# A change to a kernel

A Trainium2 kernel in raw Bass. Each change is traced through the code before it is run; then its result is given, and at the end why.

## The inputs

The reference program's inputs, by name, type and shape:

~~~text
L0_attn_x: float32 [2, 1024, 256]
L0_attn_weight_qkv: float32 [3072, 256]
L0_attn_weight_proj: float32 [256, 2048]
L0_ffn_SU_ug: float32 [256]
L0_ffn_SU_dp: float32 [1024]
L0_ffn_Wscale_ug: float32 [2048]
L0_ffn_Wscale_dp: float32 [256]
L0_ffn_W_up: float32 [1024, 256]
L0_ffn_W_gate: float32 [1024, 256]
L0_ffn_W_down: float32 [256, 1024]
L0_c: float32 [2, 256]
L0_wmod: float32 [256, 1536]
~~~

## The kernel

This version passes the check below. Parts that the changes do not touch are left out, as marked.

~~~python
import numpy as np
import concourse.bass as bass
from concourse import mybir
from contextlib import ExitStack
F32 = mybir.dt.float32
F32R = mybir.dt.float32r
BF16 = mybir.dt.bfloat16
ALU = mybir.AluOpType
ACT = mybir.ActivationFunctionType
AX = mybir.AxisListType
P = 128
B, SEQ, HID = 2, 1024, 256
NKV, QPG, D = 4, 4, 128
INTER = 1024
KH = HID // P
NT = SEQ // P
NM = INTER // P
CH = 512
CT = CH // P
NC_B = SEQ // CH
LP = 2
NP = NT // LP
GW = (QPG + 2) * D
SCALE = float(D) ** -0.5
EPS = 1e-5
MASKED = -1e30
STEPS = [NT - 1 - s for s in range(NT)]
UNITS = [(i, j) for i in STEPS for j in range(i + 1)]
NU = len(UNITS)
LAST = {i: max(n for n, u in enumerate(UNITS) if u[0] == i) for i in STEPS}
SA, CA, GA, SB, CB, GB = range(6)
SCORES_AT = {7: (0, 2, 6, 8), 6: (0, 2, 4, 8), 5: (0, 2, 4, 6), 4: (0, 0, 0, 0), 3: (0, 0, 0, 0), 2: (0, 0, 0, 0), 1: (0, 0, 0, 0)}
PROJECT_AT = 1
KEEP = 1
# ... lines 35 to 40 left out
    def values(n):
        out.append(("V", n, 0))
        i, j = UNITS[n]
        if i < STEPS[0] and j == min(PROJECT_AT, i):
            out.append(("Y", i + 1, 0))
# ... lines 46 to 53 left out
WALK = walk()
PIECES = [0, 1, 4, 5, 2, 3]
FIRST = [("P", 0), ("P", 1), ("G", 0), ("P", 2), ("G", 1), ("D", 0), ("P", 3), ("G", 2), ("D", 1), ("P", 4), ("G", 3),
         ("D", 2), ("P", 5), ("G", 4), ("D", 3), ("L", 0), ("G", 5), ("D", 4), ("L", 1), ("G", 6), ("D", 5), ("L", 2),
         ("G", 7), ("L", 3), ("D", 6)]
def halves(i):
    n = (i + 1) * P
    return (2, n // 2) if n > CH else (1, n)
def build(nc, x_in, wqkv, wproj, wmod, c_cols, wug, wdn, su_ug, su_dp, ws_ug, ws_dp, ident_in, mask_in, had_in, out):
    ctx = ExitStack()
    with ctx:
        def sb(name, shape, dt=F32):
            return ctx.enter_context(nc.sbuf_tensor(name, shape, dt))
        def sem(name):
            return ctx.enter_context(nc.semaphore(name))
        x = sb("x", [P, B * NT, HID])
        h_hi = sb("h_hi", [P, KH, B * SEQ], F32R)
        h_lo = sb("h_lo", [P, KH, B * SEQ], F32R)
# ... lines 72 to 84 left out
        w_lo = sb("w_lo", [P, KH, GW], F32R)
        wp_raw = sb("wp_raw", [P, QPG, HID])
        wp_hi = sb("wp_hi", [P, QPG, HID], F32R)
        wp_lo = sb("wp_lo", [P, QPG, HID], F32R)
        raw_down = sb("raw_down", [P, NM * HID])
        had_r = [sb(f"had_r{n}", [P, 2 * P], F32R)[:, :] for n in range(2)]
        ga_row = sb("ga_row", [P, B, HID])
        cols = sb("cols", [P, 6, KH, B])
        ident = sb("ident", [P, P])
        ident_b = sb("ident_b", [P, P], BF16)
# ... lines 95 to 97 left out
        rinv = sb("rinv", [P, 2, QPG])
        xhat0 = sb("xhat", [P, LP, HID])
        h320 = sb("h32", [P, KH, LP * P])
        stats = sb("stats", [P, 2, LP, 6])
# ... lines 102 to 109 left out
        sc = sb("sc", [P, 4, KH, B])
        scb = sb("scb", [P, KH, B, P])
        flat = prob[:, :, :, :].rearrange("p a h n -> p (a h n)")
        def part(start, *shape):
            size = int(np.prod(shape))
            names = "abcd"[:len(shape)]
            return flat[:, start:start + size].rearrange(
                f"p ({' '.join(names)}) -> p {' '.join(names)}", **dict(zip(names, shape)))
        vt = prob[:, 1, 0, :]
        xhat = [xhat0, part(0, LP, HID)]
        h32 = [h320, part(512, KH, LP * P)]
        wmod_sb = part(1024, KH, 6 * HID)
        mask_f = part(5120, 1, P)
        guard_a, guard_b = part(5248, B, HID), part(5760, B, HID)
        had_f = part(6272, 2, 2 * P)
        raw = [prob[:, n // 2, n % 2 * 2:n % 2 * 2 + 2, CH:2 * CH] for n in range(4)]
        raw += [raw_down[:, n * KH * CH:(n + 1) * KH * CH].rearrange("p (k n) -> p k n", k=KH) for n in range(2)]
        raw_dn = raw_down[:, :].rearrange("p (a k o n) -> p a k o n", a=2, k=KH, o=2)
        sum_dn, dif_dn = part(1024, 2, KH, HID), part(2048, 2, KH, HID)
        g32, silu, yt = (prob[:, n // 2, n % 2 * 2:n % 2 * 2 + 2, 0:CH] for n in range(3))
        o_out = prob[:, 1, 2, :].rearrange("p (t n) -> p t n", t=CT)
        raw_hi = [w_hi[:, :, 0:CH], o_hi[:, :, :]]
        raw_lo = [w_lo[:, :, 0:CH], o_lo[:, :, :]]
        wu_hi = q_hi[:, :, :].rearrange("p (k b) n -> p k (b n)", k=KH)
        wu_lo = q_lo[:, :, :].rearrange("p (k b) n -> p k (b n)", k=KH)
        wd_hi = [a[:, :].rearrange("p (m n) -> p m n", m=4) for a in (k_hi, k_lo)]
        wd_lo = [a[:, :, :].rearrange("p m d -> p (m d)").rearrange("p (m n) -> p m n", m=4) for a in (v_hi, v_lo)]
        g_hi, g_lo = pt_hi, pt_lo
        psum = [ctx.enter_context(nc.psum_tensor(f"ps{n}", [P, 2 * CH], F32)) for n in range(4)]
        S = [psum[0], psum[1]]
        T = [psum[2][:, 0:CH], psum[2][:, CH:2 * CH]]
        X = [psum[3][:, 0:CH], psum[3][:, CH:2 * CH]]
        O = [X[s % 2] for s in range(NT - 1)] + [psum[1][:, CH:2 * CH]]
        x_in_s = [sem(f"x_loaded{c}") for c in range(NC_B)] + [sem("x_loaded_rest")]
        c_s, ident_s, small_s = sem("c_loaded"), sem("ident_loaded"), sem("small_loaded")
        wmod_s = [sem(f"wmod_loaded{n}") for n in range(2)]
        wraw_s = sem("w_raw_loaded")
        wpraw_s = sem("wp_raw_loaded")
        consts = sem("constants_made")
        silu_e = sem("mod_exp")
        silu_c = sem("mod_silu")
        mod_mm = sem("mod_multiplied")
        mod_ok, gate_ok = sem("mod_ready"), sem("gate_ready")
        dve_self = sem("dve_self")
        pool_self = sem("pool_self")
        dve_gate, act_gate, pool_gate = sem("dve_gate"), sem("act_gate"), sem("pool_gate")
        ln = [{k: sem(f"ln{r}_{k}") for k in ("stats", "aggr", "vare", "rstd", "xhat", "tr", "h32", "hi", "lo")} for r in range(3)]
        LN_SLOTS = [2, 1, 1]
        qkv_done, qkv_hi, qkv_lo = sem("qkv_done"), sem("qkv_hi"), sem("qkv_lo")
        vt_done, vtr_done, v_hi_s, v_lo_s = sem("vt_done"), sem("vtr_done"), sem("v_hi_done"), sem("v_lo_done")
        s_done, max_done, exp_done = sem("scores_done"), sem("max_done"), sem("exp_done")
        rinv_done, prob_done = sem("rinv_done"), sem("prob_done")
        t_done, pth_done, ptl_done = sem("transposed"), sem("pt_hi_done"), sem("pt_lo_done")
        pv_done, oh_done, ol_done = sem("pv_done"), sem("o_hi_done"), sem("o_lo_done")
        y_done, add_done = sem("y_done"), sem("x_added")
        w_ready, wp_ready = sem("w_ready"), sem("wp_ready")
        raw_s = [sem(f"raw_loaded{n}") for n in range(5)]
        had_s, fly_s = sem("had_loaded"), sem("butterflies")
        rhi_s, rlo_s, fmm_s, fhi_s, wf_ok = (sem("raw_hi_done"), sem("raw_lo_done"), sem("hadamard_done"),
                                             sem("wf_hi"), sem("wf_ready"))
        rlo0_s, rhi1_s = sem("raw_lo_first_done"), sem("raw_hi_second_done")
        gu_s, silu_s, g32_s, ghi_s, g_ok = sem("gate_up_done"), sem("silu_done"), sem("g32_done"), sem("g_hi_done"), sem("g_ready")
        dn_s, yt_s, ytr_s, fin_s, out_s = sem("down_done"), sem("yt_done"), sem("y_transposed"), sem("out_ready"), sem("out_stored")
        PER_PE = {qkv_done: 12, vtr_done: 2, s_done: 32, t_done: NU, pv_done: NU, y_done: NT}
        PER_ACT = {qkv_hi: 10, vt_done: 2, v_hi_s: 2, exp_done: 32, pth_done: NU, oh_done: NT}
        PER_DVE = {qkv_lo: 10, v_lo_s: 2, max_done: 32, rinv_done: 32, ptl_done: NU, ol_done: NT, add_done: NT}
        PER_POOL = {prob_done: 32}
        per = {s.name: n for d in (PER_PE, PER_ACT, PER_DVE, PER_POOL) for s, n in d.items()}
        TURNS = B * NKV
        def this(s, t, k):
            return (t + 1) * per[s.name] + k
        CHUNKS = [("v", 0, 0), ("v", 0, 1), ("k", 0, 0), ("k", 0, 1)]
        CHUNKS += [("q", h, 1) for h in range(QPG)] + [("q", h, 0) for h in range(QPG)]
        def bank(c):
            return psum[c // 2][:, c % 2 * CH:(c % 2 + 1) * CH] if c < 4 else X[c % 2]
        def score_banks(i, h):
            at = 0 if halves(i)[0] == 2 else h // 2 * CH
            return S[h % 2][:, at:at + halves(i)[0] * CH]
        def ln_step(r, b, g, slot):
            if r == 1:
                return b * NKV + g, b * -NT + g * LP + NT, b * -1 + 1, b
            n = g * LN_SLOTS[r] + slot
            return n, r // 2 * NT + n * LP, r // 2, r // 2
        W = [X if n == 1 else T for n in range(len(PIECES))]
        def ln_bank(r, g, slot):
            return T[g % 2] if r == 2 else T[slot]
        block = ctx.enter_context(nc.Block())
        @block.sync
        def _(sp):
            sp.sem_inc(out_s, 16)
            def load_x(c):
                sp.dma_start(x[:, c * CT:(c + 1) * CT, :],
                             x_in[c * CT:(c + 1) * CT, :, :].rearrange("t p n -> p t n")).then_inc(x_in_s[min(c, NC_B)], 16)
            def load_wmod(n):
                part_n = slice((0, 2, 6)[n] * HID, (0, 2, 6)[n + 1] * HID)
                sp.dma_start(wmod_sb[:, :, part_n], wmod[:, part_n].rearrange("(k p) n -> p k n", p=P)).then_inc(wmod_s[n], 16)
            sp.dma_start(sc[:, 0, :, :], c_cols).then_inc(c_s, 16)
            load_x(0)
            load_wmod(0)
            load_x(1)
            sp.dma_start(w_raw[:, :, :], wqkv[0, :, :].rearrange("p (k n) -> p k n", k=KH)).then_inc(wraw_s, 16)
            load_wmod(1)
            load_x(2)
            load_x(3)
            sp.dma_start(had_f, had_in.rearrange("p (a n) -> p a n", a=2)).then_inc(had_s, 16)
            sp.dma_start(raw_down[:, :], wdn).then_inc(raw_s[4], 16)
            with sp.Fori(0, B) as b:
                with sp.Fori(0, NKV) as g:
                    t = b * NKV + g
                    sp.wait_ge(wp_ready, t + 1)
                    sp.dma_start(wp_raw[:, :, :],
                                 wproj[bass.ds(g, 1), :, :].rearrange("a p (h n) -> p (a h) n", h=QPG)).then_inc(wpraw_s, 16)
                    sp.wait_ge(w_ready, t + 1)
                    sp.dma_start(w_raw[:, :, :],
                                 wqkv[bass.ds(g + 1, 1), :, :].rearrange("a p (k n) -> p (a k) n", k=KH)).then_inc(wraw_s, 16)
            wide = sum(i + 1 for i in STEPS if i >= CT)
            sp.wait_ge(t_done, this(t_done, TURNS - 1, wide))
            for n in range(4):
                sp.dma_start(raw[n], wug[n, :, :].rearrange("p (k n) -> p k n", k=KH)).then_inc(raw_s[n], 16)
            with sp.Fori(0, B * NC_B) as c:
                sp.wait_ge(fin_s, (c + 2) * 2)
                sp.dma_start(out[bass.ds(c * CT, CT), :, :].rearrange("t p n -> p t n"), o_out).then_inc(out_s, 16)
            sp.wait_ge(out_s, 16 * (B * NC_B + 1))
        @block.gpsimd
        def _(pool):
            g_ = nc.gpsimd
            pool.sem_inc(prob_done, per["prob_done"])
            pool.sem_inc(wp_ready, 1)
            g_.memset(mhalf[:, :], -0.5).then_inc(pool_self, 1)
            link = [1]
            def ln_rstd(r, b, g, slot):
                n = ln_step(r, b, g, slot)[0]
                pool.wait_ge(ln[r]["vare"], n + 1)
                g_.tensor_tensor(rstd[:, slot, :], vare[:, slot, :], mhalf[:, :], ALU.pow).then_inc(ln[r]["rstd"], 1)
            def ln_low(r, b, g, slot):
                n, block, _, _ = ln_step(r, b, g, slot)
                pool.wait_ge(ln[r]["hi"], n + LN_SLOTS[r] + 1)
                at = bass.ds(block * P, LP * P)
                g_.tensor_tensor(h_lo[:, :, at], h32[slot][:, :, :], h_hi[:, :, at].bitcast(F32), ALU.subtract).then_inc(ln[r]["lo"], 1)
            def split_w():
                g_.tensor_scalar(w_hi[:, :, :], w_raw[:, :, :], 1.0, 1.0, ALU.mult, ALU.mult).then_inc(pool_self, 1)
            for r, slots in enumerate(LN_SLOTS):
                pool.sem_inc(ln[r]["lo"], slots)
            pool.wait_ge(pool_self, 1)
            for slot in range(2):
                ln_rstd(0, 0, 0, slot)
            pool.wait_ge(wraw_s, 16)
            split_w()
            for slot in range(2):
                ln_rstd(0, 0, 1, slot)
            for g in range(NP // 2):
                for slot in range(2):
                    ln_low(0, 0, g, slot)
            pool.wait_ge(raw_s[4], 16)
            pool.wait_ge(mod_mm, 2)
            a = raw_dn
            g_.tensor_tensor(sum_dn, a[:, :, :, 0, :], a[:, :, :, 1, :], ALU.add)
            g_.tensor_tensor(dif_dn, a[:, :, :, 0, :], a[:, :, :, 1, :], ALU.subtract).then_inc(fly_s, 1)
            pool.wait_ge(fly_s, 1)
            for one, z in enumerate((sum_dn, dif_dn)):
                g_.tensor_tensor(a[:, 0, :, one, :], z[:, 0, :, :], z[:, 1, :, :], ALU.add)
                last = g_.tensor_tensor(a[:, 1, :, one, :], z[:, 0, :, :], z[:, 1, :, :], ALU.subtract)
            last.then_inc(fly_s, 1)
            pool.wait_ge(fly_s, 2)
            pool.wait_ge(gate_ok, 1)
            with pool.Fori(0, B) as b:
                with pool.Fori(0, NKV) as g:
                    t = b * NKV + g
                    ln_rstd(1, b, g, 0)
                    pool.wait_ge(wpraw_s, (t + 1) * 16)
                    g_.tensor_tensor(wp_raw[:, :, :], wp_raw[:, :, :],
                                     ga_row[:, bass.ds(b, 1), :].to_broadcast([P, QPG, HID]), ALU.mult).then_inc(pool_self, 1)
                    pool.wait_ge(y_done, this(y_done, t, 0))
                    pool.wait_ge(pool_self, t * 3 + 3)
                    pool.sem_inc(pool_gate, 1)
                    g_.tensor_scalar(wp_hi[:, :, :], wp_raw[:, :, :], 1.0, 1.0, ALU.mult, ALU.mult).then_inc(pool_self, 1)
                    pool.wait_ge(pool_self, t * 3 + 4)
                    g_.tensor_tensor(wp_lo[:, :, :], wp_raw[:, :, :], wp_hi[:, :, :].bitcast(F32), ALU.subtract).then_inc(wp_ready, 1)
                    ln_low(1, b, g, 0)
                    for s, i in enumerate(STEPS):
                        for h in range(QPG):
                            e = QPG * s + h
# ... lines 292 to 303 left out
            def raw_high(n):
                if n >= 2:
                    pool.wait_ge(fmm_s, (n - 1) * KH)
                g_.tensor_scalar(raw_hi[n % 2], raw[PIECES[n]], 1.0, 1.0, ALU.mult, ALU.mult).then_inc(rhi_s, 1)
# ... lines 308 to 321 left out
        def _(act):
# ... lines 323 to 337 left out
            def ln_modulate(r, b, g, slot):
# ... lines 339 to 345 left out
                for k in range(KH):
                    for to in (h32[slot][:, k, :], h_hi[:, k, at])[:2 if r == 1 else 1]:
                        last = a_.activation(to, ln_bank(r, g, slot)[:, k * LP * P:(k + 1) * LP * P], ACT.Identity,
                                             scale=cols[:, bass.ds(gain, 1), k, bass.ds(batch, 1)].rearrange("p a b -> p (a b)"),
                                             bias=cols[:, bass.ds(shift, 1), k, bass.ds(batch, 1)].rearrange("p a b -> p (a b)"))
                last.then_inc(ln[r]["hi" if r == 1 else "h32"], 1)
            act.wait_ge(mod_ok, 1)
# ... lines 353 to 359 left out
                    def v_high():
                        for n in range(2):
                            act.wait_ge(vtr_done, this(vtr_done, t, n + 1))
                            a_.activation(v_hi[:, 4 * n:4 * n + 4, :].rearrange("p j d -> p (j d)"), T[n],
                                          ACT.Copy).then_inc(v_hi_s, 1)
                    def chunk(c):
                        what, h, half = CHUNKS[c]
                        act.wait_ge(qkv_done, this(qkv_done, t, c + 1))
                        span = slice(half * CH, (half + 1) * CH)
                        if what == "v":
                            a_.activation(vt[:, span], bank(c), ACT.Copy).then_inc(vt_done, 1)
                        elif what == "k":
                            a_.activation(k_hi[:, span], bank(c), ACT.Copy).then_inc(qkv_hi, 1)
                        else:
                            a_.activation(q_hi[:, h, span], bank(c), ACT.Copy, scale=SCALE).then_inc(qkv_hi, 1)
                    waiting = []
                    def exps():
                        while waiting:
                            i, h = waiting.pop(0)
                            s = NT - 1 - i
                            nb, w = halves(i)
                            act.wait_ge(max_done, this(max_done, t, QPG * s + h + 1))
                            a_.activation(prob[:, s % 2, h, 0:nb * w].rearrange("p (a n) -> p a n", a=nb),
                                          score_banks(i, h).rearrange("p (a n) -> p a n", a=nb)[:, :, 0:w],
                                          ACT.Exp, bias=nmax[:, s % 2, h:h + 1],
                                          accum_out=rsum[:, s % 2, h:h + 1]).then_inc(exp_done, 1)
# ... lines 386 to 408 left out
            def weights_high(n):
                piece = PIECES[n]
                for k in range(KH):
# ... lines 412 to 415 left out
                    else:
                        for one in range(2):
                            m = 2 * (piece - 4) + one
                            last = a_.activation(wd_hi[k][:, m, :], W[n][k][:, one * HID:(one + 1) * HID],
                                                 ACT.Identity, scale=su_d[:, 4 * k + m:4 * k + m + 1])
                        last.then_inc(fhi_s, 1)
            def gate(c, m):
                act.wait_ge(g32_s, c * NM + m + 1)
                act.wait_ge(gu_s, c * NM + m + 1)
                a_.activation(silu[:, m % 2, :], S[m % 2][:, 0:CH], ACT.Silu,
                              scale=ws_u[:, NM + m:NM + m + 1]).then_inc(silu_s, 1)
            def down_out(c):
                act.wait_ge(ytr_s, c * KH + KH)
                for k in range(KH):
                    act.wait_ge(dn_s, c * KH + k + 1)
                    act.sem_inc(act_gate, 1)
                    a_.activation(yt[:, k, :], X[k], ACT.Identity,
                                  scale=cols[:, GB, k, bass.ds(c // NC_B, 1)]).then_inc(yt_s, 1)
            for what, n in FIRST:
                if what == "P":
                    weights_high(n)
                if what == "G":
                    gate(0, n)
                if what == "L":
                    ln_modulate(2, 0, n, 0)
            with act.Fori(1, B * NC_B) as c:
                gate(c, 0)
                down_out(c - 1)
                for m in range(1, NM):
                    gate(c, m)
            down_out(B * NC_B - 1)
        @block.vector
        def _(dve):
            v_ = nc.vector
            for s, n in PER_DVE.items():
                dve.sem_inc(s, n)
            dve.sem_inc(g32_s, 2)
            dve.sem_inc(fin_s, 2)
            count = [0]
            def link(ins):
                count[0] += 1
                ins.then_inc(dve_self, 1)
                dve.wait_ge(dve_self, count[0])
            dve.wait_ge(silu_e, 1)
            link(v_.tensor_scalar(sc[:, 2, :, :], sc[:, 1, :, :], 1.0, None, ALU.add))
            link(v_.reciprocal(sc[:, 3, :, :], sc[:, 2, :, :]))
            link(v_.tensor_tensor(sc[:, 1, :, :], sc[:, 0, :, :], sc[:, 3, :, :], ALU.mult))
            v_.tensor_copy(scb[:, :, :, :], sc[:, 1, :, :].unsqueeze(3).to_broadcast([P, KH, B, P])).then_inc(silu_c, 1)
            def guard(dst, tmp1, tmp2):
                link(v_.scalar_tensor_tensor(tmp1, dst, -1.0, dst, ALU.mult, ALU.max))
                link(v_.tensor_scalar(tmp1, tmp1, 0.25, None, ALU.max))
                link(v_.tensor_scalar(tmp2, dst, 0.0, 2.0, ALU.is_ge, ALU.mult))
                return v_.scalar_tensor_tensor(dst, tmp2, -1.0, tmp1, ALU.add, ALU.mult)
            def ln_front(r, b, g, slot):
                s = ln[r]
                n, block, _, _ = ln_step(r, b, g, slot)
                for j in range(LP):
                    last = v_.bn_stats(stats[:, slot, j, :], x[:, bass.ds(block + j, 1), :].rearrange("p a n -> p (a n)"))
                last.then_inc(s["stats"], 1)
                dve.wait_ge(s["stats"], n + 1)
                dve.sem_inc(dve_gate, 1)
                for j in range(LP):
                    last = v_.bn_aggr(mv[:, slot, j, :], stats[:, slot, j, :])
                last.then_inc(s["aggr"], 1)
                dve.wait_ge(s["aggr"], n + 1)
                v_.tensor_scalar(vare[:, slot, :], mv[:, slot, :, 1], EPS, None, ALU.add).then_inc(s["vare"], 1)
            def ln_normalise(r, b, g, slot):
                s = ln[r]
                n, block, _, _ = ln_step(r, b, g, slot)
                dve.wait_ge(s["tr"], n + 1)
                dve.wait_ge(s["rstd"], n + 1)
                for j in range(LP):
                    last = v_.tensor_scalar(xhat[slot][:, j, :], x[:, bass.ds(block + j, 1), :].rearrange("p a n -> p (a n)"),
                                            mv[:, slot, j, 0:1], rstd[:, slot, j:j + 1], ALU.subtract, ALU.mult)
                last.then_inc(s["xhat"], 1)
            def ln_high(r, b, g, slot):
                n, block, _, _ = ln_step(r, b, g, slot)
                dve.wait_ge(ln[r]["h32"], n + LN_SLOTS[r] + 1)
                v_.tensor_copy(h_hi[:, :, block * P:(block + LP) * P], h32[slot][:, :, :]).then_inc(ln[r]["hi"], 1)
            dve.wait_ge(x_in_s[0], 16)
            for slot in range(2):
                ln_front(0, 0, 0, slot)
            for slot in range(2):
                ln_normalise(0, 0, 0, slot)
            dve.wait_ge(x_in_s[1], 16)
            for slot in range(2):
                ln_front(0, 0, 1, slot)
            dve.wait_ge(mod_mm, 1)
            link(v_.tensor_copy(cols[:, 0:2, :, :], X[1][:, 0:2 * KH * B].rearrange("p (v k b) -> p v k b", v=2, k=KH)))
            v_.tensor_scalar(cols[:, CA, :, :], cols[:, CA, :, :], 1.0, None, ALU.add).then_inc(mod_ok, 1)
            for slot in range(2):
                ln_high(0, 0, 0, slot)
            for slot in range(2):
                ln_normalise(0, 0, 1, slot)
            dve.wait_ge(pool_self, 2)
            v_.tensor_tensor(w_lo[:, :, :], w_raw[:, :, :], w_hi[:, :, :].bitcast(F32), ALU.subtract).then_inc(w_ready, 1)
            for slot in range(2):
                ln_high(0, 0, 1, slot)
            dve.wait_ge(mod_mm, 2)
            v_.tensor_copy(ga_row[:, :, :], X[0].rearrange("p (b n) -> p b n", b=B))
            link(v_.tensor_copy(cols[:, 2:6, :, :], X[1][:, 2 * KH * B:6 * KH * B].rearrange("p (v k b) -> p v k b", v=4, k=KH)))
            dve.wait_ge(ident_s, 16)
            v_.tensor_copy(ident_b[:, :], ident[:, :])
            dve.wait_ge(had_s, 16)
            for n in range(2):
                v_.tensor_copy(had_r[n], had_f[:, n, :])
            dve.wait_ge(small_s, 5 * 16)
            v_.tensor_copy(mask_b[:, :], mask_f[:, 0, :]).then_inc(consts, 1)
            v_.tensor_scalar(cols[:, CB, :, :], cols[:, CB, :, :], 1.0, None, ALU.add).then_inc(mod_ok, 1)
            guard(ga_row[:, :, :], guard_a, guard_b).then_inc(gate_ok, 1)
            link(guard(cols[:, GB, :, :], sc[:, 2, :, :], sc[:, 3, :, :]))
            link(v_.tensor_tensor(cols[:, GB, :, :], cols[:, GB, :, :],
                                  ws_d[:, :].unsqueeze(2).to_broadcast([P, KH, B]), ALU.mult))
            dve.wait_ge(x_in_s[2], (B - 1) * NC_B * 16)
            with dve.Fori(0, B) as b:
                with dve.Fori(0, NKV) as g:
                    t = b * NKV + g
                    def chunk(c):
                        what, h, half = CHUNKS[c]
                        if what == "v":
                            return
                        span = slice(half * CH, (half + 1) * CH)
                        dve.wait_ge(qkv_hi, this(qkv_hi, t, c - 1))
                        if what == "k":
                            v_.tensor_tensor(k_lo[:, span], bank(c), k_hi[:, span].bitcast(F32), ALU.subtract).then_inc(qkv_lo, 1)
                        else:
                            v_.scalar_tensor_tensor(q_lo[:, h, span], bank(c), SCALE, q_hi[:, h, span].bitcast(F32),
                                                    ALU.mult, ALU.subtract).then_inc(qkv_lo, 1)
                    def v_low():
                        for n in range(2):
                            dve.wait_ge(v_hi_s, this(v_hi_s, t, n + 1))
                            v_.tensor_tensor(v_lo[:, 4 * n:4 * n + 4, :].rearrange("p j d -> p (j d)"), T[n],
                                             v_hi[:, 4 * n:4 * n + 4, :].rearrange("p j d -> p (j d)").bitcast(F32),
                                             ALU.subtract).then_inc(v_lo_s, 1)
                    waiting, fresh = [], False
                    def inverse(left=0):
                        while len(waiting) > left:
                            i, h = waiting.pop(0)
                            s = NT - 1 - i
                            dve.wait_ge(exp_done, this(exp_done, t, QPG * s + h + 1))
                            v_.reciprocal(rinv[:, s % 2, h:h + 1], rsum[:, s % 2, h:h + 1]).then_inc(rinv_done, 1)
                    for what, n, h in WALK:
                        if what == "C":
                            chunk(n)
                            if n >= 10:
                                inverse()
                            if n == 3:
                                v_low()
                            if n == 0:
                                dve.wait_ge(add_done, this(add_done, t, 0))
                                ln_front(1, b, g, 0)
                            if n == 3:
                                ln_normalise(1, b, g, 0)
                        if what == "S":
                            s = NT - 1 - n
                            nb, w = halves(n)
                            dve.wait_ge(s_done, this(s_done, t, QPG * s + h + 1))
                            v_.tensor_reduce(nmax[:, s % 2, h:h + 1],
                                             score_banks(n, h).rearrange("p (a n) -> p a n", a=nb)[:, :, 0:w],
                                             AX.XY, ALU.max, negate=True).then_inc(max_done, 1)
                            inverse()
                            waiting.append((n, h))
                            fresh = True
                        if what == "T":
                            dve.wait_ge(pth_done, this(pth_done, t, n + 1))
                            v_.tensor_tensor(pt_lo[:, n % 3, :], T[n % 2], pt_hi[:, n % 3, :].bitcast(F32),
                                             ALU.subtract).then_inc(ptl_done, 1)
                            i, j = UNITS[n]
                            inverse(KEEP if fresh and j < i else 0)
                            fresh = False
                        if what == "V" and n == LAST[UNITS[n][0]]:
                            s = NT - 1 - UNITS[n][0]
                            dve.wait_ge(oh_done, this(oh_done, t, s + 1))
                            v_.tensor_tensor(o_lo[:, s % 2, :], O[s], o_hi[:, s % 2, :].bitcast(F32),
                                             ALU.subtract).then_inc(ol_done, 1)
                        if what == "Y":
                            s = NT - 1 - n
                            dve.wait_ge(y_done, this(y_done, t, s + 1))
                            row = x[:, bass.ds(b * NT + n, 1), :].rearrange("p a n -> p (a n)")
                            v_.tensor_tensor(row, O[s][:, 0:HID], row, ALU.add).then_inc(add_done, 1)
            def raw_low(n):
                if n == 1:
                    dve.wait_ge(rhi1_s, 1)
                else:
                    dve.wait_ge(rhi_s, n)
                v_.tensor_tensor(raw_lo[n % 2], raw[PIECES[n]], raw_hi[n % 2].bitcast(F32), ALU.subtract).then_inc(rlo_s, 1)
            def weights_low(n):
                piece = PIECES[n]
                for k in range(KH):
# ... lines 605 to 609 left out
                    else:
                        for one in range(2):
                            m = 2 * (piece - 4) + one
                            last = v_.scalar_tensor_tensor(wd_lo[k][:, m, :], W[n][k][:, one * HID:(one + 1) * HID],
                                                           su_d[:, 4 * k + m:4 * k + m + 1], wd_hi[k][:, m, :].bitcast(F32),
                                                           ALU.mult, ALU.subtract)
                        last.then_inc(wf_ok, 1)
            raw_low(1)
            def gated(c, m):
                dve.wait_ge(silu_s, c * NM + m + 1)
                v_.scalar_tensor_tensor(g32[:, m % 2, :], S[m % 2][:, CH:2 * CH], ws_u[:, m:m + 1], silu[:, m % 2, :],
                                        ALU.mult, ALU.mult).then_inc(g32_s, 1)
                dve.wait_ge(g32_s, c * NM + m + 3)
                v_.tensor_copy(g_hi[:, m % 2, :], g32[:, m % 2, :]).then_inc(ghi_s, 1)
                dve.wait_ge(ghi_s, c * NM + m + 1)
                v_.tensor_tensor(g_lo[:, m % 2, :], g32[:, m % 2, :], g_hi[:, m % 2, :].bitcast(F32),
                                 ALU.subtract).then_inc(g_ok, 1)
            def finish(c):
                dve.wait_ge(out_s, (c + 1) * 16)
                for a in range(2):
                    dve.wait_ge(ytr_s, (c + 1) * KH + a + 1)
                    v_.tensor_tensor(o_out[:, 2 * a:2 * a + 2, :], T[a].rearrange("p (j n) -> p j n", j=2),
                                     x[:, bass.ds(c * CT + 2 * a, 2), :], ALU.add).then_inc(fin_s, 1)
            for what, n in FIRST:
                if what == "P":
                    weights_low(n)
                    if 0 < n < len(PIECES) - 1:
                        raw_low(n + 1)
                    if n == 4:
                        ln_front(2, 0, 0, 0)
                        ln_normalise(2, 0, 0, 0)
                        ln_front(2, 0, 1, 0)
                if what == "G":
                    gated(0, n)
                if what == "L":
                    if n + 1 < NP:
                        ln_normalise(2, 0, n + 1, 0)
                    ln_high(2, 0, n, 0)
                    if n + 2 < NP:
                        ln_front(2, 0, n + 2, 0)
            with dve.Fori(1, B * NC_B) as c:
                gated(c, 0)
                gated(c, 1)
                finish(c - 1)
                for m in range(2, NM):
                    gated(c, m)
            finish(B * NC_B - 1)
        @block.tensor
        def _(pe):
            mm, tr = nc.tensor.matmul, nc.tensor.transpose
            for s, n in PER_PE.items():
                pe.sem_inc(s, n)
            pe.sem_inc(ytr_s, KH)
            def three(dst, w_h, w_l, r_h, r_l, start, stop):
                mm(dst, w_h, r_h, start=start, stop=False)
                mm(dst, w_h, r_l, start=False, stop=False)
                return mm(dst, w_l, r_h, start=False, stop=stop)
            for r, slots in enumerate(LN_SLOTS):
                pe.sem_inc(ln[r]["tr"], slots)
            def modulation(dst, v):
                for k in range(KH):
                    for a in range(KH):
                        last = mm(dst[:, k * B:(k + 1) * B], wmod_sb[:, a, v * HID + k * P:v * HID + (k + 1) * P],
                                  sc[:, 1, a, :], start=a == 0, stop=a == KH - 1)
                return last
            def ln_transpose(r, b, g, slot):
                n = ln_step(r, b, g, slot)[0]
                if r == 0:
                    pe.wait_ge(ln[r]["h32"], n + 1)
                elif r == 2 and n > 0:
                    pe.wait_ge(ln[r]["h32"], n)
                pe.wait_ge(ln[r]["xhat"], n + 1)
                for k in range(KH):
                    for j in range(LP):
                        last = tr(ln_bank(r, g, slot)[:, (k * LP + j) * P:(k * LP + j + 1) * P],
                                  xhat[slot][:, j, k * P:(k + 1) * P], ident[:, :])
                last.then_inc(ln[r]["tr"], 1)
            pe.wait_ge(silu_c, 1)
            pe.wait_ge(wmod_s[0], 16)
            for v in (SA, CA):
                last = modulation(X[1][:, v * KH * B:(v + 1) * KH * B], v)
            last.then_inc(mod_mm, 1)
            pe.wait_ge(ident_s, 16)
            for slot in range(2):
                ln_transpose(0, 0, 0, slot)
            for slot in range(2):
                ln_transpose(0, 0, 1, slot)
            pe.wait_ge(wmod_s[1], 16)
            for b in range(B):
                for a in range(KH):
                    mm(X[0][:, b * HID:(b + 1) * HID], scb[:, a, b, :], wmod_sb[:, a, GA * HID:(GA + 1) * HID],
                       start=a == 0, stop=a == KH - 1)
            for v in (GA, SB, CB, GB):
                last = modulation(X[1][:, v * KH * B:(v + 1) * KH * B], v)
            last.then_inc(mod_mm, 1)
            pe.wait_ge(ln[0]["lo"], NP + LN_SLOTS[0])
            with pe.Fori(0, B) as b:
                with pe.Fori(0, NKV) as g:
                    t = b * NKV + g
                    def chunk(c):
                        what, h, half = CHUNKS[c]
                        if c == 0:
                            pe.wait_ge(exp_done, this(exp_done, t, 0))
                            pe.wait_ge(w_ready, t + 1)
                            pe.wait_ge(ln[1]["lo"], t + 1)
                        elif c == 3:
                            pe.wait_ge(add_done, this(add_done, t, 0))
                        elif c == 4:
                            pe.wait_ge(consts, 1)
                        elif c >= 6:
                            pe.wait_ge(qkv_lo, this(qkv_lo, t, c - 3))
                        at = {"q": h, "k": QPG, "v": QPG + 1}[what] * D
                        span = bass.ds(b * SEQ + half * CH, CH)
                        for k in range(KH):
                            last = three(bank(c), w_hi[:, k, at:at + D], w_lo[:, k, at:at + D],
                                         h_hi[:, k, span], h_lo[:, k, span], k == 0, k == KH - 1)
                        last.then_inc(qkv_done, 1)
                    def v_transpose():
                        pe.wait_ge(ptl_done, this(ptl_done, t, 0))
                        for n in range(2):
                            pe.wait_ge(vt_done, this(vt_done, t, n + 1))
                            for j in range(4):
                                last = tr(T[n][:, j * P:(j + 1) * P], vt[:, (4 * n + j) * P:(4 * n + j + 1) * P], ident[:, :])
                            last.then_inc(vtr_done, 1)
                    for what, n, h in WALK:
                        if what == "C":
                            chunk(n)
                        if what == "VT":
                            v_transpose()
                        if what == "L":
                            pe.wait_ge(v_lo_s, this(v_lo_s, t, 1))
                            ln_transpose(1, b, g, 0)
                        if what == "S":
                            s = NT - 1 - n
                            e = QPG * s + h
                            if e < QPG:
                                pe.wait_ge(qkv_lo, this(qkv_lo, t, 3 + e))
                            if e >= 2:
                                pe.wait_ge(exp_done, this(exp_done, t, e - 1 if n >= CT or n == CT - 1 and h < 2 else e - 3))
                            nb, w = halves(n)
                            wide = max(w, 2 * P)
                            q_at = slice(n * P, (n + 1) * P)
                            dst = score_banks(n, h)
                            for a in range(nb):
                                mm(dst[:, a * CH:a * CH + wide], q_hi[:, h, q_at], k_hi[:, a * w:a * w + wide],
                                   start=True, stop=False)
                            at = (nb - 1) * CH + w - P
                            mm(dst[:, at:at + P], ident_b[:, :], mask_b[:, :], start=False, stop=False)
                            for a in range(nb):
                                mm(dst[:, a * CH:a * CH + wide], q_hi[:, h, q_at], k_lo[:, a * w:a * w + wide],
                                   start=False, stop=False)
                            for a in range(nb):
                                last = mm(dst[:, a * CH:a * CH + wide], q_lo[:, h, q_at], k_hi[:, a * w:a * w + wide],
                                          start=False, stop=True)
                            last.then_inc(s_done, 1)
                        if what == "T":
                            i, j = UNITS[n]
                            s = NT - 1 - i
                            if n >= 2:
                                pe.wait_ge(ptl_done, this(ptl_done, t, n - 1))
                            elif n == 1:
                                pe.wait_ge(v_lo_s, this(v_lo_s, t, 2))
                            else:
                                pe.wait_ge(ln[1]["hi"], t + 2)
                            for h in range(QPG):
                                if j == 0:
                                    pe.wait_ge(prob_done, this(prob_done, t, QPG * s + h + 1))
                                last = tr(T[n % 2][:, h * P:(h + 1) * P], prob[:, s % 2, h, j * P:(j + 1) * P], ident[:, :])
                            last.then_inc(t_done, 1)
                        if what == "V":
                            i, j = UNITS[n]
                            s = NT - 1 - i
                            if j == 0 and s == 0:
                                pe.wait_ge(qkv_lo, this(qkv_lo, t, 9))
# ... lines 784 to 792 left out
                        if what == "Y":
# ... lines 794 to 797 left out
                            for h in range(QPG):
                                last = three(O[s][:, 0:HID], o_hi[:, s % 2, h * P:(h + 1) * P], o_lo[:, s % 2, h * P:(h + 1) * P],
                                             wp_hi[:, h, :], wp_lo[:, h, :], h == 0, h == QPG - 1)
                            last.then_inc(y_done, 1)
            def weights(n):
# ... lines 803 to 811 left out
                for k in range(KH):
                    for src in (0, 1):
                        mat = minus if k and src else plus
                        mm(W[n][k], mat, raw_hi[n % 2][:, src, :], start=not src, stop=False)
                        last = mm(W[n][k], mat, raw_lo[n % 2][:, src, :], start=False, stop=bool(src))
                    last.then_inc(fmm_s, 1)
            def gate_up(c, m):
                pe.wait_ge(g32_s, c * NM + m + 1)
                at = m // 2 * CH + m % 2 * P
                for a in (0, 1):
                    for k in range(KH):
                        col = at + (0 if a else 2 * P)
                        last = three(S[m % 2][:, a * CH:(a + 1) * CH], wu_hi[:, k, col:col + P], wu_lo[:, k, col:col + P],
                                     h_hi[:, k, bass.ds(c * CH, CH)], h_lo[:, k, bass.ds(c * CH, CH)],
                                     k == 0, k == KH - 1)
                last.then_inc(gu_s, 1)
            def down(c, m):
                if m == 0:
                    pe.wait_ge(yt_s, (c + 1) * KH)
                pe.wait_ge(g_ok, c * NM + m + 1)
                for k in range(KH):
                    last = three(X[k], wd_hi[m // 4][:, m % 4, k * P:(k + 1) * P], wd_lo[m // 4][:, m % 4, k * P:(k + 1) * P],
                                 g_hi[:, m % 2, :], g_lo[:, m % 2, :], m == 0, m == NM - 1)
                    if m == NM - 1:
                        last.then_inc(dn_s, 1)
            def back(c):
                pe.wait_ge(yt_s, (c + 2) * KH)
                for a in range(2):
                    pe.wait_ge(fin_s, c * 2 + a + 1)
                    for j in range(2):
                        for k in range(KH):
                            last = tr(T[a][:, j * HID + k * P:j * HID + (k + 1) * P],
                                      yt[:, k, (2 * a + j) * P:(2 * a + j + 1) * P], ident[:, :])
                    last.then_inc(ytr_s, 1)
# ... lines 846 to 874 left out
def kernel(**inputs):
    import concourse.bacc as bacc
    from concourse.bass_utils import run_bass_kernel_spmd
    def get(name):
        return np.asarray(inputs[name])
    x = np.ascontiguousarray(get("L0_attn_x").reshape(B * NT, P, HID))
    w = get("L0_attn_weight_qkv").reshape(NKV, GW, KH, P).transpose(0, 3, 2, 1).reshape(NKV, P, KH * GW)
    w = np.concatenate([w, w[:1]])
    wp = get("L0_attn_weight_proj").reshape(HID, NKV, QPG, D).transpose(1, 3, 2, 0).reshape(NKV, P, QPG * HID)
    up_gate = np.stack([get("L0_ffn_W_up"), get("L0_ffn_W_gate")]).reshape(2, 4, 2 * P, KH, P)
    wug = up_gate.transpose(1, 4, 3, 0, 2).reshape(4, P, KH * CH)
    wdn = get("L0_ffn_W_down").reshape(HID, 2, 2, 2, P)
    wdn = wdn.transpose(4, 2, 1, 3, 0).reshape(P, NM * HID)
    n = np.arange(P)
    had = np.array([[1.0]])
    while len(had) < P:
        had = np.block([[had, had], [had, -had]])
    had = np.concatenate([s * had / n ** 0.5 for n in (HID, INTER) for s in (1, -1)], axis=1).astype(np.float32)
    arrays = {
        "x": x, "wqkv": w, "wproj": wp, "wmod": get("L0_wmod"),
# ... lines 895 to 902 left out
    for name, a in arrays.items():
        a = np.ascontiguousarray(a)
        feed[f"in_{name}"] = a
        args.append(nc.dram_tensor(f"in_{name}", a.shape, mybir.dt.from_np(a.dtype), kind="ExternalInput").ap())
    args.append(nc.dram_tensor("out_y", (B * NT, P, HID), F32, kind="ExternalOutput").ap())
    build(nc, *args)
    r = run_bass_kernel_spmd(nc, [feed], core_ids=[0])
    return r.results[0]["out_y"].reshape(B, SEQ, HID)
~~~

## The check

Each version is built for the chip and then run in the instruction-level simulator with its race detector on. The run must end, and the outputs must be finite and agree with the reference within bounds. A version can fail by a data race, a semaphore race, a deadlock, NaN or inf, wrong values, a read of memory that it has not written, or a refusal by the build. The simulator fills memory that was never written with NaN and refuses most reads of bytes that still belong to an earlier tile.

## Change 1, to the kernel above

~~~diff
--- before.py
+++ after.py
@@ -207,8 +207,8 @@
             load_x(0)
             load_wmod(0)
             load_x(1)
+            load_wmod(1)
             sp.dma_start(w_raw[:, :, :], wqkv[0, :, :].rearrange("p (k n) -> p k n", k=KH)).then_inc(wraw_s, 16)
-            load_wmod(1)
             load_x(2)
             load_x(3)
             sp.dma_start(had_f, had_in.rearrange("p (a n) -> p a n", a=2)).then_inc(had_s, 16)
@@ -501,7 +501,7 @@
             for slot in range(2):
                 ln_front(0, 0, 1, slot)
             dve.wait_ge(mod_mm, 1)
-            link(v_.tensor_copy(cols[:, 0:2, :, :], X[1][:, 0:2 * KH * B].rearrange("p (v k b) -> p v k b", v=2, k=KH)))
+            link(v_.tensor_copy(cols[:, 0:2, :, :], S[0][:, 0:2 * KH * B].rearrange("p (v k b) -> p v k b", v=2, k=KH)))
             v_.tensor_scalar(cols[:, CA, :, :], cols[:, CA, :, :], 1.0, None, ALU.add).then_inc(mod_ok, 1)
             for slot in range(2):
                 ln_high(0, 0, 0, slot)
@@ -513,7 +513,7 @@
                 ln_high(0, 0, 1, slot)
             dve.wait_ge(mod_mm, 2)
             v_.tensor_copy(ga_row[:, :, :], X[0].rearrange("p (b n) -> p b n", b=B))
-            link(v_.tensor_copy(cols[:, 2:6, :, :], X[1][:, 2 * KH * B:6 * KH * B].rearrange("p (v k b) -> p v k b", v=4, k=KH)))
+            link(v_.tensor_copy(cols[:, SB:GB + 1, :, :], X[1][:, SB * KH * B:(GB + 1) * KH * B].rearrange("p (v k b) -> p v k b", v=3, k=KH)))
             dve.wait_ge(ident_s, 16)
             v_.tensor_copy(ident_b[:, :], ident[:, :])
             dve.wait_ge(had_s, 16)
@@ -687,20 +687,20 @@
             pe.wait_ge(silu_c, 1)
             pe.wait_ge(wmod_s[0], 16)
             for v in (SA, CA):
-                last = modulation(X[1][:, v * KH * B:(v + 1) * KH * B], v)
+                last = modulation(S[0][:, v * KH * B:(v + 1) * KH * B], v)
             last.then_inc(mod_mm, 1)
             pe.wait_ge(ident_s, 16)
             for slot in range(2):
                 ln_transpose(0, 0, 0, slot)
+            pe.wait_ge(wmod_s[1], 16)
+            for v in (SB, CB, GB):
+                modulation(X[1][:, v * KH * B:(v + 1) * KH * B], v)
             for slot in range(2):
                 ln_transpose(0, 0, 1, slot)
-            pe.wait_ge(wmod_s[1], 16)
             for b in range(B):
                 for a in range(KH):
-                    mm(X[0][:, b * HID:(b + 1) * HID], scb[:, a, b, :], wmod_sb[:, a, GA * HID:(GA + 1) * HID],
-                       start=a == 0, stop=a == KH - 1)
-            for v in (GA, SB, CB, GB):
-                last = modulation(X[1][:, v * KH * B:(v + 1) * KH * B], v)
+                    last = mm(X[0][:, b * HID:(b + 1) * HID], scb[:, a, b, :], wmod_sb[:, a, GA * HID:(GA + 1) * HID],
+                              start=a == 0, stop=a == KH - 1)
             last.then_inc(mod_mm, 1)
             pe.wait_ge(ln[0]["lo"], NP + LN_SLOTS[0])
             with pe.Fori(0, B) as b:
~~~

### Trace

1. The diff, hunk by hunk.
   - Sync queue: `load_wmod(1)` (semaphore `wmod_s[1]`, `wmod_sb` columns 2*HID:6*HID) moves ahead of the first `w_raw` load.
   - Vector, first copy: `cols[:, 0:2]` is read from `S[0]` columns 0:8 instead of `X[1]` columns 0:8.
   - Vector, second copy: `cols[:, 2:6]` from `X[1]` columns 8:24 becomes `cols[:, 3:6]` from `X[1]` columns 12:24, v=3.
   - Tensor: SA and CA go to `S[0]`; the `wmod_s[1]` wait and the SB, CB, GB groups (into `X[1]`) move between the two pairs of `ln_transpose`; GA columns are no longer computed; the second `mod_mm` increment sits on the last `X[0]` matmul.

2. Sync queue. The run of issues from `sc` through `raw_down` has no wait between, so the order changes only arrival times. Each semaphore keeps its own transfer: `wmod_s[0]`, `wmod_s[1]`, and `wraw_s` at 16 for the first weight load. The destination of `load_wmod(1)` is inside `part(1024, KH, 6 * HID)`, flat elements 1024 to 4095. Could an early landing overwrite live bytes? `xhat[1]` is 0 to 511, `h32[1]` 512 to 1023, `vt` 4096 to 5119, `mask_f` from 5120, `had_f` from 6272. All are disjoint at this stage. `load_wmod(0)` fills columns 0 to 511 of each k and `load_wmod(1)` columns 512 to 1535, so the two do not overlap either.

3. Indices. SA..GB are 0..5 and `KH * B` = 4. SA writes `S[0]` columns 0:4 and CA 4:8; the vector copy reads 0:8 as v=2, k=2, b=2, which matches. SB writes `X[1]` 12:16, CB 16:20, GB 20:24; the copy reads `SB * KH * B` = 12 to `(GB + 1) * KH * B` = 24 as v=3 into `cols[:, 3:6]`. Shapes agree at [P, 3, 2, 2]. Columns 8:12 of `X[1]` are written by no modulation group and read by neither copy.

4. Does anything still need `cols[:, GA]`? The gate for attention is `ga_row`, filled from `X[0]` and multiplied into `wp_raw`. Printed direct uses are `CA`, `CB` and `GB`. `ln_modulate` takes `gain` and `shift` from lines that are left out. From `ln_step`, the last two values are 0 and 0 for r=0, 1 and 1 for r=2, and for r=1 `1 - b` and `b`. These are batch and norm selectors, fitting the pairs SA/CA and SB/CB. The function applies a normalised scale and shift, and no printed line shows index 2 reaching it. The unseen lines are not guessed further.

5. Accumulation bits. Each `modulation` group is two matmuls, a=0 with `start` and a=1 without, finished before the next group in the bank begins. The Trainium skill on PSUM says a first matmul clears the bits of its whole bank in the quadrants written, not the data. Earlier finished groups therefore keep their values. No other group is open in `S[0]` bank 0 or `X[1]`; the intervening transposes go to `T[slot]`, in psum[2]. For `X[0]`, b=0 completes a=0,1 before b=1 starts, as before.

6. Bank conflict on the first set. The vector engine waits `mod_mm >= 1`, raised on CA's last matmul. It then reads psum[0] bank 0. Meanwhile the tensor engine may write T[0], T[1] and `X[1]`: psum[2] and psum[3] banks, all different.
   The old layout had the second set in the bank being read; now it is in a separate bank, so running it without waiting for the vector copy is harmless.

7. Who next writes `S[0]` bank 0? `chunk(0)` writes `bank(0)` = psum[0][:, 0:CH]. It is preceded by `pe.wait_ge(ln[0]["lo"], NP + LN_SLOTS[0])` and `pe.wait_ge(w_ready, t + 1)`. At t=0 `w_ready` reaches 1 on the vector `w_lo` subtraction, issued after `link(v_.tensor_copy(cols[:, 0:2...`. `link` increments `dve_self` and waits for it, so that read is complete before `w_lo` issues. Ordered.

8. Second set. SB, CB, GB in `X[1]` carry no increment now; the only one is on the final `X[0]` matmul. Is the vector read of `X[1]` covered? It follows `dve.wait_ge(mod_mm, 2)`. The Trainium skill on TensorE states that matmuls start and complete in program order, so the last matmul's increment implies the earlier writes. `modulation(...)` discarding its return is then harmless. `last` is bound in the `X[0]` loop, at b=1, a=1. Values of `mod_mm`: 1 after CA, 2 after `X[0]`; no other incrementer is printed.

9. Next writers of `X`: `chunk(4)` writes `X[0]` and `chunk(5)` writes `X[1]`. `c == 4` waits `consts >= 1`, raised by the mask copy, which follows the `ga_row` copy and the linked `cols` copy on the vector queue. Is `ga_row`'s copy known finished by then? It precedes the linked copy, and the vector queue is strict FIFO. `X[1]` is closed by the `link` wait itself.

10. Operand reuse. `mod_mm >= 2` also releases `sum_dn` at 1024 and `dif_dn` at 2048 on GpSimd, over `wmod_sb`. All `wmod_sb` reads are matmuls at or before the increment, so overwriting is safe. `sc[:, 1]` and `scb` are made before `silu_c`; the vector engine's temporaries later are `sc[:, 2]` and `sc[:, 3]`, which no matmul reads.

11. Deadlock. The tensor engine now waits `wmod_s[1]` before `ln_transpose(0, 0, 1, ...)`. That DMA depends on nothing, so it lands. The vector engine's `ln_normalise(0, 0, 1)` needs `tr >= n + 1`: n=2 needs 3, and preset 2 plus the first transpose, issued before the new wait, gives it. The transposes for n=2 wait `h32 >= 3`, which follows from activation after `mod_ok`, itself from `mod_mm` 1. No cycle forms. The second `mod_mm` comes after these transposes, as earlier. GpSimd waits `mod_mm` 2 after `ln_low(0, 0, 1, ...)`, which depends on transposes issued before it.

12. Concurrent access to `cols`. The vector write to indices 3:6 and the activation reads of indices 0 and 1 for the first norm touch disjoint bytes. The CB increment follows the linked copy, and GB's `guard` follows it too. New operands are legal: vector reads one PSUM input, and matmuls write fp32 into one bank.

13. Weighing. The riskiest new access is the vector read of `S[0]` against `chunk(0)`; `link` followed by `w_ready` closes it. Next is the uncounted `X[1]` set, closed by in-order matmul completion. The residue is the unseen `gain`/`shift` selection and a possible unseen reader of GA. No fault is found; the version is forecast to pass.

Verdict before the run: it passes the check (chance of passing: 93 in 100).

### Result

The version passed the check.

## Why change 1 passed

A near version failed with a data race:

~~~text
PsumBankConflict: PSUM bank conflict (core 0): DVE READ(ps3) and the earlier PE WRITE(ps3) both use PSUM bank 7, partitions 0-31, and nothing orders them: the earlier instruction is PE instruction #24 and engine DVE is only synchronized with PE instructions through #8.
Prior Instruction I-2039 :  PE Matmult out=[dt.float32@ps3_set+530:[[1024, 128], [1, 2]]] in=[dt.float32@sc_set+6:[[16, 128], [1, 2]], dt.float32@prob_set+3712:[[8192, 128], [1, 128]]] start_tensor_calc=False stop_tensor_calc=True tile_size=(128, 128) tile_position=(0, 0) 
[cut]
~~~

From that version to this one:

~~~diff
--- before.py
+++ after.py
@@ -502,5 +502,5 @@
                 ln_front(0, 0, 1, slot)
             dve.wait_ge(mod_mm, 1)
-            link(v_.tensor_copy(cols[:, 0:2, :, :], X[1][:, 0:2 * KH * B].rearrange("p (v k b) -> p v k b", v=2, k=KH)))
+            link(v_.tensor_copy(cols[:, 0:2, :, :], S[0][:, 0:2 * KH * B].rearrange("p (v k b) -> p v k b", v=2, k=KH)))
             v_.tensor_scalar(cols[:, CA, :, :], cols[:, CA, :, :], 1.0, None, ALU.add).then_inc(mod_ok, 1)
             for slot in range(2):
@@ -688,5 +688,5 @@
             pe.wait_ge(wmod_s[0], 16)
             for v in (SA, CA):
-                last = modulation(X[1][:, v * KH * B:(v + 1) * KH * B], v)
+                last = modulation(S[0][:, v * KH * B:(v + 1) * KH * B], v)
             last.then_inc(mod_mm, 1)
             pe.wait_ge(ident_s, 16)
~~~

The change issues the SB, CB and GB matmuls into `X[1]` earlier, between the two pairs of `ln_transpose`. The easiest break is the vector engine's first copy, released by `dve.wait_ge(mod_mm, 1)` while those matmuls may still run. It holds because SA and CA now go to another bank: `last = modulation(S[0][:, v * KH * B:(v + 1) * KH * B], v)`, and the copy reads `S[0][:, 0:2 * KH * B]`.

The near version differs only in keeping both lines on `X[1]`. Its message names ps3 bank 7 and PE instruction #24. The write at `ps3_set+530` is column 18 of `X[1]`: CB, k=1, closing matmul. The count agrees: 8 matmuls for SA and CA, 8 transposes, 4 for SB, 4 for CB. DVE is synchronized only through #8, the first `mod_mm` increment, so the read is likely the first copy.

The deciding rule is in the message and the Trainium skill on PSUM: two engines on one bank and quadrant need an order, even at different columns.

In the earlier kernel these matmuls came after `ln_transpose(0, 0, 1, slot)`, whose `h32` wait needs activation work behind `mod_ok`, hence behind the linked copy. The `h32` preset is not printed; the wait in `ln_high` implies it.

On a chip. No chip run of this version is shown, and a pass in the simulator leaves that open.

The trace in hindsight. The forecast was right. Step 6 decided it: it names the copy's bank, the banks written meanwhile, and that the second set had shared the bank being read. Steps 7 and 8 close the new reuse: `chunk(0)` sits behind `w_ready`, and the last `X[0]` matmul covers the uncounted `X[1]` set by in-order completion.

Recounted: `wmod_sb` at 1024 to 4095, columns 12:24 with v=3, `mod_mm` at 1 then 2, and `tr` of 3 for n=2 all hold.

Step 4 rested on `ln_modulate`, partly left out; the pass settles, for the simulator, that dropping index 2 of `cols` harms no checked output. Step 11's link from `h32` to `mod_ok` also leans on activation lines that are not all printed.

To carry over. When matmuls are moved ahead of a wait, check every PSUM bank they write for a reader on another engine that the old wait had kept apart, even where the columns are disjoint. If results move to another bank to avoid this, check that the bank's next writer waits for the copy out.
